# A change to a kernel

A Trainium2 kernel in raw Bass. Each change is traced through the code before it is run; then its result is given, and at the end why.

## The inputs

From the reference program:

~~~python
kernel_name = 'mk_early_fusion_d1_tok_img512_r4_d4a8a2'
~~~

The reference program's inputs, by name, type and shape:

~~~text
x: float32 [4, 128, 112, 112]
txt: float32 [4, 128, 128]
L0_tok_conv_w: float32 [256, 640]
L0_tok_conv_b: float32 [256]
L0_tok_lin_w: float32 [128, 1024]
L0_tok_lin_b: float32 [128]
L0_attn_Wq: float32 [8, 128, 16]
L0_attn_Wk: float32 [8, 128, 16]
L0_attn_Wv: float32 [8, 128, 16]
L0_attn_bq: float32 [8, 16]
L0_attn_bk: float32 [8, 16]
L0_attn_bv: float32 [8, 16]
L0_attn_Wo: float32 [128, 128]
L0_attn_bo: float32 [128]
L0_ffn_Wq: float32 [1024, 128]
L0_ffn_bq: float32 [1024]
L0_ffn_keys: float32 [8, 2, 128, 64]
L0_ffn_w_down_embed: float32 [16384, 128]
L0_ffn_w_up_embed: float32 [16384, 128]
~~~

## The kernel

This version passes the check below. Parts that the changes do not touch are left out, as marked.

~~~python
from contextlib import ExitStack
import concourse.bass as bass
from concourse import mybir
F32 = mybir.dt.float32
BF16 = mybir.dt.bfloat16
U32 = mybir.dt.uint32
ACT = mybir.ActivationFunctionType
ALU = mybir.AluOpType
AX_X = mybir.AxisListType.X
P = 128
B, C, IMG = 4, 128, 112
D = 128
H, E = 8, 16
NP = IMG // 2
NTXT = 128
NTOK = NP * NP + NTXT
NT = -(-NTOK // P)
NPAD = NT * P
Q = 256
# ... lines 20 to 24 left out
KPART = (0, 0, 1, 1, 0, 2)
QPART = (0, 1, 0, 1, 2, 0)
SROWS = len(KPART) * E
# ... lines 28 to 34 left out
TAP_ORDER = sorted(TAPS, key=lambda t: (t[0] not in (0, 1)) or (t[1] not in (0, 1)))
PROWS = 8
NTOKSTEP = NP // PROWS
TSTEP = PROWS * NP
CH = 512
NCH = -(-NTOK // CH)
CW = [min(CH, NTOK - c * CH) for c in range(NCH)]
CT = [-(-w // P) for w in CW]
XCH = NT // 2
PER_R = H * 2 * NCH + 2 * 4
PER_X = H * XCH
WCH = (XCH + 1) // 2
PER_W = H * WCH
PAIR = 16
# ... lines 49 to 67 left out
DOTS_LAG, UPS_LAG = 5, 6
assert sum(R_LEAD) + sum(R_EARLY) == 2 * NCH and sum(D_AT) == sum(SCALE_AT) == QUAD * (sum(UP_AT) + sum(UP_LATE)) == PAIR
# ... lines 70 to 79 stand in the diff
def zero(n):
    return isinstance(n, int) and n == 0
def weighed(g, n):
    if n < 0:
        return g * PER_W - WCH + (n + XCH) // 2 + 1
    return g * PER_W + n // XCH * WCH + n % XCH // 2 + 1
def row_base(g, h):
    if zero(g):
        return h * 2 * NCH
    return g * PER_R - 8 + h * 2 * NCH + 2 * sum(h > at + 1 for heads in SUB_HEADS for at in heads)
def row_bank(g, h, i):
    return (row_base(0 if zero(g) else 1, h) + i) % 3
def sub_bank(a, c4, att):
    return sub_index(1, a, c4, att) % 3
def sub_index(g, a, c4, att):
    if not att:
# ... lines 96 to 99 left out
    for later, at, start in ((1, R_LEAD, sum(R_EARLY)), (2, R_EARLY, 0)):
# ... lines 101 to 108 left out
def dma_count(b, n, per=(NTOKSTEP + 1) // 2, other=NTOKSTEP // 2):
    return 16 * (b * (per if n % 2 == 0 else other) + n // 2 + 1)
class Tally:
    def __init__(self, per):
        self.per, self.base, self.k = per, 0, 0
# ... lines 114 to 120 left out
def early_fusion(nc, x, txt, conv_w, conv_b, lin_wt, lin_b, wq, wk, wv, bq, bk, bvo, wo,
                 ffn_wq, ffn_bq, ffn_keys_t, table, ident, sel_w, sel_v, part_masks, iota8, out):
    with ExitStack() as ctx:
        def sb(name, shape, dt):
            return ctx.enter_context(nc.sbuf_tensor(name, shape, dt))
        def sem(name):
            return ctx.enter_context(nc.semaphore(name))
        kst = sb("key_stack", [P, H, NPAD], BF16)
# ... lines 129 to 132 left out
        qst = sb("query_stack", [P, H, Q], BF16)
        xrow = (qst[:, :, :].rearrange("p h q -> p (h q)").bitcast(F32)
                .rearrange("p (c t d) -> p c t d", c=2, t=4))
        probs = sb("probs", [P, 4, 2 * Q], F32)
# ... lines 137 to 145 left out
        wo_sb = sb("wo_sb", [P, D], F32)
        cols = sb("cols", [P, 4], F32)
# ... lines 148 to 154 stand in the diff
        ones3 = sb("ones3", [3, P], BF16)
        qparts = sb("qparts", [P, 3, Q], BF16)
        shared = sb("shared", [P, 3 * CH // 2], F32)
        parts = shared[:, :].bitcast(BF16).rearrange("p (a n) -> p a n", a=3)
        o_n = shared[:, 0:2 * D].rearrange("p (a d) -> p a d", a=2)
        c_t = shared[:, 2 * D:2 * D + Q]
# ... lines 161 to 170 left out
        o_t = sb("o_t", [P, Q], F32)
# ... lines 172 to 192 left out
        ostage = sb("ostage", [P, 2, D], F32)
        txt_sb = o_t[:, 0:D]
        gflat = gat[:, :, :].rearrange("p a b -> p (a b)")
        cw = gflat[:, 0:1280].rearrange("p (o n) -> p o n", o=2)
        lw = gflat[:, 1280:2304].rearrange("p (k d) -> p k d", k=8)
        fq = gflat[:, 2304:3328].rearrange("p (h d) -> p h d", h=FH)
        fk = gflat[:, 3328:4352].rearrange("p (h e) -> p h e", h=FH)
        fb = gflat[:, 4352:4376].rearrange("p (h r) -> p h r", h=FH)
        cb = gflat[:, 4376:4378]
# ... lines 202 to 213 stand in the diff
        set_act = sem("set_act")
        set_dve = sem("set_dve")
# ... lines 216 to 226 left out
        k_ready = sem("k_ready")
        kf_ready = sem("kf_ready")
# ... lines 229 to 242 stand in the diff
        max_turned = sem("max_turned")
        max_placed = sem("max_placed")
        x_ready = sem("x_ready")
# ... lines 246 to 273 left out
        out_ready = sem("out_ready")
        out_stored = [sem("out_stored0"), sem("out_stored1")]
        dots_done = sem("dots_done")
# ... lines 277 to 283 stand in the diff
            supertile(0, 0, True, False, False, False, True)
            supertile(1, 1, True, True, False, True, True)
# ... lines 286 to 298 left out
        def settled(eng):
            eng.sem_inc(passed[eng], 1)
        block = ctx.enter_context(nc.Block())
        @block.sync
        def _(sp):
            def setup():
                pairs = [
# ... lines 306 to 311 left out
                    (wq_sb[:, :], wq), (wk_sb[:, :], wk), (wv_sb[:, :], wv), (wo_sb[:, :], wo),
# ... lines 313 to 319 stand in the diff
                for dst, src in pairs:
                    sp.dma_start(dst, src).then_inc(const_in, 16)
            def build(b):
                def load_slab(n):
                    i = n % 2
                    if n >= 2:
                        sp.wait_ge(tok_ready, b * NTOKSTEP + n - 1)
                    elif not zero(b):
                        sp.wait_ge(tok_ready, b * NTOKSTEP)
                        sp.wait_ge(pv_done, b * SUP * PER_W)
                    lo, hi = max(0, 2 * PROWS * n - 1), min(IMG, 2 * PROWS * (n + 1) + 1)
# ... lines 331 to 336 stand in the diff
                    sp.wait_ge(out_turned, b * SUP * H)
                sp.dma_start(txt_sb, txt[bass.ds(b, 1), :, :].rearrange("b t d -> (b t) d")).then_inc(txt_in, 16)
                for c in range(NCH):
# ... lines 340 to 361 stand in the diff
        @block.gpsimd
        def _(pool):
            def gather(f, first_f, last_rows):
                for j in range(NPAIR):
# ... lines 366 to 370 left out
                    settled(pool)
                    rows = last_rows if a else P
                    for k in range(PAIR):
                        col = (j % 4) * PAIR + k
                        pool.indirect_dma_start(
                            gat[0:rows, (j % RING) * PAIR + k, :], None, table,
                            bass.IndirectOffsetOnAxis(ap=idx[a][0:rows, col:col + 1], axis=0),
# ... lines 378 to 387 left out
        def _(act):
            def setup():
                act.wait_ge(set_pe, 1)
                for i in range(3):
                    act.activation(w_tap[:, 4 * i:4 * i + 4, :], XB[i][:, :].rearrange("p (t d) -> p t d", d=D),
                                   ACT.Copy).then_inc(set_act, 1)
                act.wait_ge(set_pe, 2)
                ws4 = w_s[:, :].rearrange("p (h c e) -> p h c e", h=FH, c=2)
                for i, bk_ in enumerate((bank[0], bank[1], UP, MISC)):
                    c, hh = i // 2, i % 2
                    act.activation(ws4[:, 4 * hh:4 * hh + 4, c, :], bk_[:, :].rearrange("p (h e) -> p h e", e=NE),
                                   ACT.Copy).then_inc(set_act, 1)
                act.wait_ge(set_pe, 3)
                bs4 = brf[:, 0:FH * 2 * NE].rearrange("p (h c e) -> p h c e", h=FH, c=2)
                for i, bk_ in enumerate((bank[0], bank[1], UP, MISC)):
                    c, hh = i // 2, i % 2
                    act.activation(bs4[:, 4 * hh:4 * hh + 4, c, :], bk_[0:3, :].rearrange("p (h e) -> p h e", e=NE),
                                   ACT.Copy).then_inc(set_act, 1)
            def build(b):
                def tok(n):
# ... lines 408 to 418 stand in the diff
                tok(1)
                for c in range(NCH):
                    w, nt = CW[c], CT[c]
                    if c == NCH - 1:
                        act.wait_ge(txt_ready, b + 1)
                        act.activation(h_t[:, NP * NP:NTOK], XB[2][:, 0:P], ACT.Copy).then_inc(tok_copied, 1)
# ... lines 425 to 428 left out
                    elif not zero(b):
# ... lines 430 to 437 stand in the diff
                    act.activation(h_t[:, c * CH:c * CH + nt * P], XB[2][:, 0:nt * P], ACT.Copy).then_inc(xt_copied, 1)
                    act.wait_ge(k_ready, b * NCH + c + 1)
                    if c or not zero(b):
                        act.wait_ge(kparts_ready, b * NCH + c)
                    act.activation(work_f[:, 0:w], MISC[:, 0:w], ACT.Identity, bias=cols[:, 1:2]).then_inc(kf_ready, 1)
                    act.wait_ge(v_ready, b * NCH + c + 1)
                    full = w // P
                    last = act.activation(v4[:, 4 * c:4 * c + full, :, 0:E],
                                          PV[:, 0:full * P].rearrange("p (t h e) -> p t h e", t=full, e=E), ACT.Copy)
                    if w % P:
                        r = w % P
                        last.then_inc(v_copied, 1)
# ... lines 450 to 456 stand in the diff
                def gexp(j, f):
                    act.wait_ge(z_ready, f * NPAIR + j + 1)
                    act.activation(ge[:, :], gz[:, 2, :], ACT.Exp, scale=-GELU_C).then_inc(e_ready, 1)
                def scale_rows(j, f, i0, n):
                    for k in range(i0, i0 + n):
                        if k == 0:
# ... lines 463 to 472 stand in the diff
                def head_out(n, h):
                    act.wait_ge(pv_done, n * PER_W + (h + 1) * WCH)
                    if not (zero(n) and h == 0):
                        act.wait_ge(out_turned, n * H + h)
                    act.activation(o_t[:, :], PV[:, 0:Q], ACT.Copy).then_inc(ot_ready, 1)
                def heads_copy(n):
# ... lines 479 to 486 stand in the diff
                    busy = sel if h >= UPS_LAG else left
                    done = 0
                    for p in range(XCH):
                        if att:
                            n = h * XCH + p
                            act.wait_ge(x_ready, g * PER_X + n + 1)
                            if not (zero(g) and n < 4):
                                act.wait_ge(pv_done, weighed(g, n - 4))
                            act.activation(probs[:, n % 4, :], SCORES[n % 2][:, :], ACT.Exp, scale=E ** -0.5)\
                                .then_inc(exp_done, 1)
                            if p == 1:
                                if h:
# ... lines 499 to 511 stand in the diff
                                elif ahead:
                                    place_max(g + 1, 0)
                        if sel and h == 1 and p == 3:
                            act.wait_ge(x2_turned, g)
                            act.activation(x2t, MISC[:, 0:Q], ACT.Copy).then_inc(x2t_ready, 1)
# ... lines 517 to 524 left out
                if att and not ahead:
                    head_out(g, H - 1)
                    heads_copy(g)
            schedule(act, setup, build, supertile)
        @block.vector
        def _(dve):
# ... lines 531 to 537 left out
            def setup():
                def step(ins):
                    dve.wait_ge(set_dve, ts(ins.then_inc(set_dve, 1)))
                step(dve.memset(kst[:, :, NTOK:NPAD], 0.0))
                step(dve.memset(kst[SHIFT:P, :, 0:NTOK], 0.0))
                step(dve.memset(kst[SHIFT:SHIFT + 3, :, 0:NTOK], 1.0))
                step(dve.memset(vals_sb[:, :], 0.0))
                step(dve.memset(v4[:, 0:NT - 1, :, E:E + 1], 1.0))
                step(dve.memset(v4[0:NTOK - (NT - 1) * P, NT - 1, :, E:E + 1], 1.0))
                step(dve.memset(h_t[:, NTOK:NPAD], 0.0))
                step(dve.memset(mneg[:, :, :], 0.0))
# ... lines 549 to 555 stand in the diff
                step(dve.tensor_copy(brh, brf))
                step(dve.tensor_scalar(brt, brh, masks[:, 0:1], -1.0, ALU.mult, ALU.mult))
                step(dve.tensor_tensor(brt, brt, brf, ALU.add))
                step(dve.tensor_copy(brh, brt))
                step(dve.tensor_scalar(brf, brh, masks[:, 1:2], -1.0, ALU.mult, ALU.mult))
                step(dve.tensor_tensor(brow[:, :], brf, brt, ALU.add))
                ts.end()
            def split(src, parts, w, tally_step):
                tally_step(dve.tensor_copy(parts[:, 0, 0:w], src))
                tally_step(dve.tensor_tensor(src, src, parts[:, 0, 0:w], ALU.subtract))
                tally_step(dve.tensor_copy(parts[:, 1, 0:w], src))
                return dve.tensor_tensor(parts[:, 2, 0:w], src, parts[:, 1, 0:w], ALU.subtract)
            def rsqrt(n, step):
                v, r, t = ln[:, 0, 0:n], ln[:, 3, 0:n], ln[:, 4, 0:n]
                step(dve.tensor_scalar(v, mv[:, 0:n, 1], EPS, None, ALU.add))
                step(dve.tensor_scalar(lnu[:, 0, 0:n], v.bitcast(U32), 1, None, ALU.logical_shift_right))
                step(dve.tensor_scalar(r.bitcast(U32), lnu[:, 0, 0:n], -1.0, RSQRT_SEED, ALU.mult, ALU.add))
                for _ in range(3):
                    step(dve.tensor_tensor(t, v, r, ALU.mult))
                    step(dve.tensor_tensor(t, t, r, ALU.mult))
                    step(dve.tensor_scalar(t, t, -0.5, 1.5, ALU.mult, ALU.add))
                    step(dve.tensor_tensor(r, r, t, ALU.mult))
            def build(b):
# ... lines 579 to 591 stand in the diff
                    dve.wait_ge(build_dve, tb(last.then_inc(build_dve, 1)))
                    settled(dve)
# ... lines 594 to 602 stand in the diff
                        last = dve.tensor_scalar(xrow[:, c % 2, t, :], hrow[:, c % 2, t, :], mv[:, t, 0:1],
# ... lines 604 to 616 stand in the diff
                    ta.begin(g)
                def step(ins):
                    ins.then_inc(att_dve, 1)
                    fill()
                    dve.wait_ge(att_dve, ta(ins))
# ... lines 622 to 653 left out
                def gelu_arg(j, f):
# ... lines 655 to 659 left out
                    a, c0 = j // 4, (j % 4) * PAIR
# ... lines 661 to 663 left out
                    gelu_step(f, k + 3, dve.tensor_tensor(gz[:, 3, :], x, wn[:, a, c0:c0 + PAIR], ALU.mult))
                def gelu_val(j, f):
# ... lines 666 to 669 left out
                    if j > 1 or not zero(f):
                        dve.wait_ge(row_scaled, f * PER_UP + (j - 1) * PAIR)
                    dve.tensor_tensor(gv[:, j % 2, :], gz[:, 1, :], gz[:, 3, :], ALU.mult).then_inc(val_ready, 1)
                def out_add(a, f):
                    dve.wait_ge(up_done, f * PER_UQ + (a + 1) * 64 // QUAD)
                    if not zero(f):
                        dve.wait_ge(out_stored[a], f * 16)
                    dve.wait_ge(residual_kept, f + 1)
                    dve.tensor_reduce(ostage[:, a, :], UP[:, :].rearrange("p (q d) -> p d q", q=QUAD), AX_X, ALU.add)\
                        .then_inc(up_summed, 1)
                    dve.wait_ge(up_summed, f * 2 + a + 1)
# ... lines 681 to 687 stand in the diff
                    a, c = i // NCH, i % NCH
                    dve.wait_ge(r_ready, row_base(n, h) + i + 1)
                    dve.tensor_reduce(mxp[:, a, c:c + 1], ROWS[row_bank(n, h, i)][:, 0:CW[c]], AX_X, ALU.max).then_inc(r_free, 1)
                def minus_max(n, h, step):
                    dve.wait_ge(r_free, row_base(n, h) + 2 * NCH)
                    step(dve.tensor_reduce(mx[:, 0, :], mxp[:, :, :], AX_X, ALU.max))
                    if not (zero(n) and h == 0):
                        dve.wait_ge(max_turned, n * H + h)
                    step(dve.tensor_scalar(mneg[:, :, 0], mx[:, 0, :], -1.0, None, ALU.mult))
                    dve.scalar_tensor_tensor(out=mneg[:, :, 1], in0=mx[:, 0, :], scalar=-1.0, in1=mneg[:, :, 0],
                                             op0=ALU.mult, op1=ALU.subtract).then_inc(mneg_ready, 1)
                def norm_head(n, h, step):
                    dve.wait_ge(out_turned, n * H + h + 1)
                    o3 = MISC[:, 0:34].rearrange("p (a c) -> p a c", a=2)
                    step(dve.reciprocal(rcp[:, :, :], o3[:, :, E:E + 1]))
                    dve.tensor_tensor(o_n[:, :, h * E:(h + 1) * E], o3[:, :, 0:E], rcp[:, :, :].to_broadcast([P, 2, E]),
# ... lines 704 to 729 left out
                def sub_top(n, a, c4):
                    if c4 == 0:
                        tl.begin(n * 2 + a)
                    dve.wait_ge(r_ready, sub_index(n + 1, a, c4, att) + 1)
# ... lines 734 to 744 left out
                    if c4 == 3:
                        dve.wait_ge(r_free, sub_index(n + 1, a, 3, att) + 1)
# ... lines 747 to 792 left out
                for h in range(H):
# ... lines 794 to 804 left out
                    for p in range(XCH):
# ... lines 806 to 835 left out
                        if left and h == 2 and p == 3:
                            out_add(0, g - 2)
                        if h == 6 and p == 3:
                            if left:
                                out_add(1, g - 2)
                                dve.wait_ge(out_ready, (g - 1) * 2)
# ... lines 842 to 845 left out
                if att:
                    if not ahead:
# ... lines 848 to 850 left out
                settled(dve)
# ... lines 852 to 865 stand in the diff
                    terms = [(pp, s_, o) for pp, s_ in TAPS[tap] for o in range(2)]
                    for i, (pp, s_, o) in enumerate(terms):
                        pe.matmul(XB[n // 4][:, (n % 4) * D:(n % 4 + 1) * D], cw[:, o, s_ * C:(s_ + 1) * C],
                                  lw[:, 2 * pp + o, :], start=(i == 0), stop=(i == len(terms) - 1))
                for k in range(8):
                    last = pe.matmul(PV[:, 0:1], lw[:, k, :], cb[:, k % 2:k % 2 + 1], start=(k == 0), stop=(k == 7))
                last.then_inc(set_pe, 1)
                where = (bank[0], bank[1], UP, MISC)
# ... lines 874 to 886 left out
                pe.wait_ge(set_dve, SETUP_DVE)
            def build(b):
                def tok(n, k0=0, k1=len(TAP_ORDER)):
                    if n >= NTOKSTEP:
                        return
                    if k0 == 0:
                        pe.wait_ge(slab_in[n % 2], dma_count(b, n))
                        if n >= 2:
                            pe.wait_ge(tok_copied, b * (NTOKSTEP + 1) + n - 1)
                    ps = XB[n % 2][:, 0:TSTEP].rearrange("p (i j) -> p i j", j=NP)
                    for k in range(k0, k1):
                        tap = TAP_ORDER[k]
                        dy, dx = tap
                        i0 = 1 if (n == 0 and dy < 0) else 0
                        i1 = PROWS - 1 if (n == NTOKSTEP - 1 and dy > 1) else PROWS
                        j0, j1 = (1 if dx < 0 else 0), (NP - 1 if dx > 1 else NP)
                        r0, c0 = 2 * i0 + dy + 1, 2 * j0 + dx
                        last = pe.matmul(ps[:, i0:i1, j0:j1], w_tap[:, k, :],
                                         slab[n % 2][:, r0:r0 + 2 * (i1 - i0 - 1) + 1:2, c0:c0 + 2 * (j1 - j0 - 1) + 1:2],
# ... lines 906 to 919 stand in the diff
                    pe.wait_ge(exp_done, b * SUP * PER_X)
# ... lines 921 to 923 left out
                tok(0)
                tok(1)
                for c in range(NCH):
                    w, nt = CW[c], CT[c]
# ... lines 928 to 933 left out
                        pe.wait_ge(hrow_ready, b * NCH + c - 1)
# ... lines 935 to 947 stand in the diff
                    for t in range(nt):
                        last = pe.transpose(XB[2][:, t * P:(t + 1) * P], xrow[:, c % 2, t, :], idf[:, :])
# ... lines 950 to 958 stand in the diff
                        pe.matmul(PV[0:m, t * P:(t + 1) * P], tok_cols, wv_sb[:, :], start=True, stop=False)
# ... lines 960 to 969 stand in the diff
                        u = j * PAIR + q * QUAD
                        if u % 64 == 0:
                            if u:
                                pe.wait_ge(up_summed, f * 2 + 1)
                            elif not zero(f):
# ... lines 975 to 978 left out
                                  start=(u % 64 == 0), stop=(u % 64 == 64 - QUAD)).then_inc(up_done, 1)
# ... lines 980 to 991 stand in the diff
                              start=True, stop=True).then_inc(r_ready, 1)
                def sub_chunk(a, c4):
                    pe.wait_ge(r_free, sub_index(g, a, c4, att) - 2)
                    pe.wait_ge(x2t_ready, g)
                    scores = ROWS[sub_bank(a, c4, att)]
# ... lines 997 to 999 left out
                def turn_max(n, h):
                    pe.wait_ge(mneg_ready, n * H + h + 1)
                    for a in range(2):
                        last = pe.matmul(MISC[SHIFT:P, a * P:(a + 1) * P], mneg[:, a, :], idb[:, :], start=True, stop=True)
                    last.then_inc(max_turned, 1)
                def turn_out(n, h):
                    pe.wait_ge(ot_ready, n * H + h + 1)
                    for a in range(2):
                        last = pe.matmul(MISC[:, 17 * a:17 * a + 17], o_t[:, a * P:(a + 1) * P], selv[:, :], start=True, stop=True)
                    last.then_inc(out_turned, 1)
                def turn_heads(n):
                    pe.wait_ge(out_normed, (n + 1) * H)
                    for a in range(2):
                        last = pe.transpose(MISC[:, a * P:(a + 1) * P], o_n[:, a, :], idf[:, :])
                    last.then_inc(heads_turned, 1)
                def project_out(n):
                    pe.wait_ge(heads_copied, n + 1)
                    for a in range(2):
                        pe.matmul(MISC[:, a * P:(a + 1) * P], c_t[:, a * P:(a + 1) * P], wo_sb[:, :], start=True, stop=False)
                        last = pe.matmul(MISC[:, a * P:(a + 1) * P], ones3[:, :], brow[:, FH * 2 * NE + D:], start=False, stop=True)
                    last.then_inc(projected, 1)
                def weigh(m, h, u):
                    if u == 0 and not (zero(m) and h == 0):
                        pe.wait_ge(ot_ready, m * H + h)
                    pe.wait_ge(exp_done, m * PER_X + h * XCH + min(2 * u + 2, XCH))
                    for t in range(4 * u, min(4 * u + 4, NT)):
                        n, k = h * XCH + t // 2, t % 2
                        v0 = (t * H + h) * 17
                        last = pe.matmul(PV[32 * (t % 4):32 * (t % 4) + 32, 0:Q], vals_sb[:, v0:v0 + 32],
                                         probs[:, n % 4, k * Q:(k + 1) * Q], start=(t < 4), stop=(t + 4 >= NT))
# ... lines 1030 to 1049 stand in the diff
                    trail = sel if h > UPS_LAG else left and (h > 0 or taken)
                    udone, late = 0, PAIR // QUAD - sum(UP_LATE)
                    for p in range(XCH):
                        if att:
                            n = h * XCH + p
                            if n >= 2:
                                pe.wait_ge(exp_done, g * PER_X + n - 1)
                            elif not zero(g):
                                pe.wait_ge(exp_done, g * PER_X - (1 if n == 0 else 0))
                            for k in range(2):
                                t = 2 * p + k
                                last = pe.matmul(SCORES[n % 2][:, k * Q:(k + 1) * Q], kst[:, h, t * P:(t + 1) * P], qst[:, h, :],
                                                 start=True, stop=True)
                            last.then_inc(x_ready, 1)
                            for chunk in row_chunks(g, h, p, ahead):
                                row_chunk(*chunk)
# ... lines 1066 to 1074 stand in the diff
                                    elif taken:
# ... lines 1076 to 1085 stand in the diff
                                if p == 7:
                                    project_out(g - 1)
                            if h and p == 4:
# ... lines 1089 to 1102 stand in the diff
                                elif taken:
                                    weigh(g - 1, H - 1, WCH - 2 + p)
                            elif p % 2:
                                weigh(g, h, (p - 3) // 2)
                        if sel and h == 1 and p == 2:
                            pe.wait_ge(x2_ready, g)
                            for a in range(2):
                                last = pe.transpose(MISC[:, a * P:(a + 1) * P], x2n[:, a, :], idf[:, :])
# ... lines 1111 to 1130 left out
def kernel(x, txt, L0_tok_conv_w, L0_tok_conv_b, L0_tok_lin_w, L0_tok_lin_b, L0_attn_Wq, L0_attn_Wk, L0_attn_Wv,
# ... lines 1132 to 1136 left out
    def by_head(w):
        return np.transpose(np.asarray(w), (1, 0, 2)).reshape(D, D)
    sel_w = np.zeros((H, E, H, 4, E), np.float32)
# ... lines 1140 to 1142 left out
    sel_v = np.zeros((P, 17), np.float32)
# ... lines 1144 to 1169 left out
~~~

## The check

Each version is built for the chip and then run in the instruction-level simulator with its race detector on. The run must end, and the outputs must be finite and agree with the reference within bounds. A version can fail by a data race, a semaphore race, a deadlock, NaN or inf, wrong values, a read of memory that it has not written, or a refusal by the build. The simulator fills memory that was never written with NaN and refuses most reads of bytes that still belong to an earlier tile.

## Change 1, to the kernel above

~~~diff
--- before.py
+++ after.py
@@ -70,10 +70,11 @@
 GELU_C = 2.0 * 0.7978845608028654
 RSQRT_SEED = float(0x5F3759DF)
 GELU_DVE = 5
-SETUP_DVE = 18
+SETUP_DVE = 17
 BUILD_DVE = 140
 ATT_DVE = 21
 NORM_DVE = 17
+NPART = len(KPART)
 PREP_DVE = 6
 SEL_DVE = 10
 PICK_DVE = 9
@@ -148,7 +149,6 @@
         brow = sb("brow", [3, FH * 2 * NE + 2 * D], BF16)
         idf = sb("idf", [P, P], F32)
         idb = sb("idb", [P, P], BF16)
-        selw = sb("selw", [P, H, 4 * E], BF16)
         selv = sb("selv", [P, 17], F32)
         masks = sb("masks", [3, 2], F32)
         iot = sb("iot", [P, 8], F32)
@@ -202,12 +202,13 @@
         NB = FH * 2 * NE + 2 * D
         brf = gflat[0:3, 4400:4400 + NB]
         brt = gflat[0:3, 6800:6800 + NB]
-        selw_f = gflat[:, 9200:9200 + H * 4 * E]
         brh = gflat[0:3, 14000:14000 + NB // 2].bitcast(BF16)
         bank = [ctx.enter_context(nc.psum_tensor(f"bank{i}", [P, 512], F32)) for i in range(8)]
         RB, XB, PV, UP, MISC = bank[0:2], bank[2:5], bank[5], bank[6], bank[7]
         ROWS, SCORES = bank[0:3], bank[3:5]
         h_dram = nc.dram_tensor("h_rows", [B * NPAD, D], F32, kind="Internal").ap()
+        k_dram = nc.dram_tensor("k_parts", [2 * P, 3, CH], BF16, kind="Internal").ap()
+        q_dram = nc.dram_tensor("q_parts", [P, 3, Q], BF16, kind="Internal").ap()
         const_in = sem("const_in")
         table_in = sem("table_in")
         set_pe = sem("set_pe")
@@ -229,14 +230,14 @@
         kparts_ready = sem("kparts_ready")
         v_ready = sem("v_ready")
         v_copied = sem("v_copied")
-        place_ready = sem("place_ready")
-        place_dve = sem("place_dve")
-        place_act = sem("place_act")
+        kparts_stored = [sem("kparts_stored0"), sem("kparts_stored1")]
+        k_placed = [sem("k_placed0"), sem("k_placed1")]
+        qparts_stored = sem("qparts_stored")
+        q_placed = sem("q_placed")
         build_dve = sem("build_dve")
         hres_in = sem("hres_in")
         qp_ready = sem("qp_ready")
         qparts_ready = sem("qparts_ready")
-        qp_act = sem("qp_act")
         r_ready = sem("r_ready")
         r_free = sem("r_free")
         mneg_ready = sem("mneg_ready")
@@ -277,7 +278,7 @@
         gelu_dve = sem("gelu_dve")
         x2c_ready = sem("x2c_ready")
         residual_kept = sem("residual_kept")
-        N_CONST = 19
+        N_CONST = 18
         def schedule(eng, setup, build, supertile):
             setup()
             build(0)
@@ -313,7 +314,7 @@
                     (cols[:, 0:1], bq), (cols[:, 1:2], bk), (cols[:, 3:4], lin_b),
                     (brf[:, FH * 2 * NE:], bvo),
                     (idf[:, :], ident),
-                    (selw_f, sel_w), (selv[:, :], sel_v),
+                    (selv[:, :], sel_v),
                     (masks[:, :], part_masks), (iot[:, :], iota8),
                 ]
                 assert len(pairs) == N_CONST, len(pairs)
@@ -331,6 +332,20 @@
                     at = 1 if n == 0 else 0
                     sp.dma_start(slab[i][:, at:at + hi - lo, :],
                                  x[bass.ds(b, 1), :, lo:hi, :].rearrange("b c r w -> (b c) r w")).then_inc(slab_in[i], 16)
+                def store_keys(c):
+                    sp.wait_ge(kparts_ready, b * NCH + c + 1)
+                    settled(sp)
+                    if c >= 2:
+                        sp.wait_ge(k_placed[c % 2], NPART * dma_count(b, c - 2))
+                        settled(sp)
+                    sp.dma_start(k_dram[c % 2 * P:c % 2 * P + P, :, 0:CW[c]], parts[:, :, 0:CW[c]])\
+                        .then_inc(kparts_stored[c % 2], 16)
+                def place_keys(c):
+                    sp.wait_ge(kparts_stored[c % 2], dma_count(b, c))
+                    settled(sp)
+                    for r in range(NPART):
+                        by_head = k_dram[c % 2 * P:c % 2 * P + P, KPART[r], 0:CW[c]].rearrange("(h e) n -> e h n", e=E)
+                        sp.dma_start(kst[r * E:(r + 1) * E, :, c * CH:c * CH + CW[c]], by_head).then_inc(k_placed[c % 2], 16)
                 load_slab(0)
                 load_slab(1)
                 if not zero(b):
@@ -340,22 +355,68 @@
                     if c + 2 < NTOKSTEP:
                         load_slab(c + 2)
                     sp.wait_ge(hrow_ready, b * NCH + c + 1)
+                    settled(sp)
                     rows = h_dram[bass.ds(b * NPAD + c * CH, CT[c] * P), :]
                     sp.dma_start(rows.rearrange("(t p) d -> p t d", p=P), hrow[:, c % 2, 0:CT[c], :])\
                         .then_inc(hrow_stored[c % 2], 16)
+                    if c:
+                        store_keys(c - 1)
+                    if c >= 2:
+                        place_keys(c - 2)
+                store_keys(NCH - 1)
+                place_keys(NCH - 2)
+                place_keys(NCH - 1)
                 sp.wait_ge(hrow_stored[0], dma_count(b, NCH - 1))
+                settled(sp)
                 sp.wait_ge(hrow_stored[1], dma_count(b, NCH - 2))
                 settled(sp)
+                sp.wait_ge(k_placed[0], NPART * dma_count(b, NCH - 1))
+                settled(sp)
+                sp.wait_ge(k_placed[1], NPART * dma_count(b, NCH - 2))
+                settled(sp)
             def supertile(g, s, att, sel, left, taken, ahead):
+                def store_queries(n):
+                    sp.wait_ge(qparts_ready, n + 1)
+                    settled(sp)
+                    sp.dma_start(q_dram[:, :, :], qparts[:, :, :]).then_inc(qparts_stored, 16)
+                def place_queries(n, u):
+                    sp.wait_ge(qparts_stored, (n + 1) * 16)
+                    settled(sp)
+                    if u or not zero(n):
+                        sp.wait_ge(q_placed, (n * 4 + u) * NPART * 16)
+                        settled(sp)
+                    if not zero(n):
+                        sp.wait_ge(x_ready, (n - 1) * PER_X + (2 * u + 2) * XCH)
+                        settled(sp)
+                    for r in range(NPART):
+                        by_head = q_dram[2 * u * E:2 * (u + 1) * E, QPART[r], :].rearrange("(h e) q -> e h q", e=E)
+                        sp.dma_start(qst[r * E:(r + 1) * E, 2 * u:2 * u + 2, :], by_head).then_inc(q_placed, 16)
+                def store_out(a):
+                    sp.wait_ge(out_ready, (g - 2) * 2 + a + 1)
+                    settled(sp)
+                    sp.dma_start(out[bass.ds((g - 2) * Q + a * P, P), :], ostage[:, a, :]).then_inc(out_stored[a], 16)
+                if att and not taken:
+                    store_queries(g)
+                    for u in range(4):
+                        place_queries(g, u)
+                elif att:
+                    place_queries(g, 3)
                 if att:
                     if not zero(g):
                         sp.wait_ge(h1_ready, g)
+                        settled(sp)
                     sp.dma_start(hres[:, :, :], h_dram[bass.ds(g * Q, Q), :].rearrange("(t p) d -> p t d", p=P))\
                         .then_inc(hres_in, 16)
+                if ahead:
+                    store_queries(g + 1)
+                    place_queries(g + 1, 0)
                 if left:
-                    for a in range(2):
-                        sp.wait_ge(out_ready, (g - 2) * 2 + a + 1)
-                        sp.dma_start(out[bass.ds((g - 2) * Q + a * P, P), :], ostage[:, a, :]).then_inc(out_stored[a], 16)
+                    store_out(0)
+                if ahead:
+                    place_queries(g + 1, 1)
+                    place_queries(g + 1, 2)
+                if left:
+                    store_out(1)
             schedule(sp, setup, build, supertile)
             for o in out_stored:
                 sp.wait_ge(o, 16 * G_ALL)
@@ -408,11 +469,6 @@
                     act.wait_ge(tok_ready, b * NTOKSTEP + n + 1)
                     act.activation(h_t[:, n * TSTEP:(n + 1) * TSTEP], XB[n % 2][:, 0:TSTEP], ACT.Identity,
                                    bias=cols[:, 2:3]).then_inc(tok_copied, 1)
-                def place(c):
-                    for h in range(1, H, 2):
-                        act.wait_ge(place_ready, (b * NCH + c) * H + h + 1)
-                        act.activation(kst[0:SROWS, h, c * CH:c * CH + CW[c]], PV[0:SROWS, 0:CW[c]], ACT.Copy)\
-                            .then_inc(place_act, 1)
                 if zero(b):
                     act.wait_ge(set_dve, SETUP_DVE)
                 tok(0)
@@ -430,8 +486,6 @@
                         act.wait_ge(hrow_stored[c % 2], dma_count(b, c) - 16)
                     act.activation(hrow[:, c % 2, 0:nt, :], RB[c % 2][:, 0:nt * P].rearrange("p (t d) -> p t d", d=D),
                                    ACT.Copy).then_inc(hrow_ready, 1)
-                    if c:
-                        place(c - 1)
                     if c + 2 < NTOKSTEP:
                         tok(c + 2)
                     act.wait_ge(xt_ready, b * NCH + c + 1)
@@ -450,7 +504,6 @@
                         last = act.activation(v4[0:r, 4 * c + full, :, 0:E],
                                               PV[0:r, full * P:(full + 1) * P].rearrange("p (h e) -> p h e", e=E), ACT.Copy)
                     last.then_inc(v_copied, 1)
-                place(NCH - 1)
                 act.wait_ge(hrow_stored[0], dma_count(b, NCH - 1))
                 act.wait_ge(hrow_stored[1], dma_count(b, NCH - 2))
             def supertile(g, s, att, sel, left, taken, ahead):
@@ -463,10 +516,6 @@
                             act.wait_ge(val_ready, f * NPAIR + j + 1)
                         row = gat[:, (j % RING) * PAIR + k, D:2 * D]
                         act.activation(row, row, ACT.Copy, scale=gv[:, j % 2, k:k + 1]).then_inc(row_scaled, 1)
-                def place_q(n, u):
-                    act.wait_ge(qp_ready, n * 5 + 2 + u)
-                    act.activation(qst[0:SROWS, 2 * u:2 * u + 2, :],
-                                   MISC[0:SROWS, :].rearrange("p (h q) -> p h q", q=Q), ACT.Copy).then_inc(qp_act, 1)
                 def place_max(n, h):
                     act.wait_ge(max_turned, n * H + h + 1)
                     act.activation(qst[SHIFT:P, h, :], MISC[SHIFT:P, 0:Q], ACT.Copy).then_inc(max_placed, 1)
@@ -479,8 +528,6 @@
                     act.wait_ge(heads_turned, n + 1)
                     act.activation(c_t, MISC[:, 0:Q], ACT.Copy).then_inc(heads_copied, 1)
                 if att and not taken:
-                    for u in range(4):
-                        place_q(g, u)
                     place_max(g, 0)
                 for h in range(H):
                     j, f = ups_of(h, g - 1)
@@ -499,13 +546,8 @@
                                     head_out(g, h - 1)
                                 elif taken:
                                     head_out(g - 1, H - 1)
-                            if taken and h == 0:
-                                if p == 2:
-                                    place_q(g, 3)
-                                if p == 6:
-                                    heads_copy(g - 1)
-                            if ahead and h in (2, 4, 6) and p == 7:
-                                place_q(g + 1, h // 2 - 1)
+                            if taken and h == 0 and p == 6:
+                                heads_copy(g - 1)
                             if p == MAX_AT + 2:
                                 if h < H - 1:
                                     place_max(g, h + 1)
@@ -549,7 +591,6 @@
                 step(dve.memset(ones3[:, :], 1.0))
                 dve.wait_ge(const_in, 16 * N_CONST)
                 step(dve.tensor_copy(idb[:, :], idf[:, :]))
-                step(dve.tensor_copy(selw[:, :, :].rearrange("p h r -> p (h r)"), selw_f))
                 dve.wait_ge(set_pe, 1)
                 step(dve.tensor_tensor(cols[:, 2:3], PV[:, 0:1], cols[:, 3:4], ALU.add))
                 dve.wait_ge(set_act, 11)
@@ -579,13 +620,8 @@
                 tb.begin(b)
                 def step(ins):
                     dve.wait_ge(build_dve, tb(ins.then_inc(build_dve, 1)))
-                def place(c, h):
-                    if c >= 0:
-                        dve.wait_ge(place_ready, (b * NCH + c) * H + h + 1)
-                        dve.tensor_copy(kst[0:SROWS, h, c * CH:c * CH + CW[c]], MISC[0:SROWS, 0:CW[c]]).then_inc(place_dve, 1)
                 for c in range(NCH):
                     w, nt = CW[c], CT[c]
-                    place(c - 1, 0)
                     dve.wait_ge(hrow_ready, b * NCH + c + 1)
                     for t in range(nt):
                         last = dve.bn_stats(st[:, t, :], hrow[:, c % 2, t, :])
@@ -594,9 +630,7 @@
                     for t in range(nt):
                         last = dve.bn_aggr(mv[:, t, :], st[:, t, :])
                     dve.wait_ge(build_dve, tb(last.then_inc(build_dve, 1)))
-                    place(c - 1, 2)
                     rsqrt(nt, step)
-                    place(c - 1, 4)
                     if c >= 2 or not zero(b):
                         dve.wait_ge(xt_ready, b * NCH + c - 1 if c >= 2 else b * NCH)
                     for t in range(nt):
@@ -604,13 +638,12 @@
                                                  ln[:, 3, t:t + 1], ALU.subtract, ALU.mult)
                     last.then_inc(xrow_ready, 1)
                     dve.wait_ge(xrow_ready, b * NCH + c + 1)
-                    place(c - 1, 6)
                     dve.wait_ge(kf_ready, b * NCH + c + 1)
-                    if c or not zero(b):
-                        dve.wait_ge(place_ready, (b * NCH + c) * H)
+                    if c:
+                        dve.wait_ge(kparts_stored[(c - 1) % 2], dma_count(b, c - 1))
                     split(work_f[:, 0:w], parts, w, step).then_inc(kparts_ready, 1)
-                for h in range(0, H, 2):
-                    place(NCH - 1, h)
+                dve.wait_ge(kparts_ready, (b + 1) * NCH)
+                settled(dve)
                 tb.end()
             def supertile(g, s, att, sel, left, taken, ahead):
                 if att:
@@ -681,7 +714,9 @@
                     dve.tensor_tensor(ostage[:, a, :], ostage[:, a, :], h1c[:, a, :], ALU.add).then_inc(out_ready, 1)
                 def query_parts(n):
                     tp.begin(n)
-                    dve.wait_ge(qp_ready, n * 5 + 1)
+                    dve.wait_ge(qp_ready, n + 1)
+                    if not zero(n):
+                        dve.wait_ge(qparts_stored, n * 16)
                     pstep(dve.tensor_scalar(work_f[:, 0:Q], MISC[:, 0:Q], cols[:, 0:1], None, ALU.add))
                     split(work_f[:, 0:Q], qparts, Q, pstep).then_inc(qparts_ready, 1)
                 def reduce(n, h, i):
@@ -852,14 +887,7 @@
             schedule(dve, setup, build, supertile)
         @block.tensor
         def _(pe):
-            def place_parts(ps, c0, parts, w, h, pattern):
-                for j in range(len(pattern) // 2):
-                    a, b = pattern[2 * j:2 * j + 2]
-                    picks = [(E, a)] if a == b else [(2 * E, a), (0, b)]
-                    for i, (at, part) in enumerate(picks):
-                        last = pe.matmul(ps[32 * j:32 * j + 32, c0:c0 + w], selw[:, h, at:at + 2 * E], parts[:, part, 0:w],
-                                         start=(i == 0), stop=(i == len(picks) - 1))
-                return last
+            image = [0]
             def setup():
                 pe.wait_ge(const_in, 16 * N_CONST)
                 for n, tap in enumerate(TAP_ORDER):
@@ -906,14 +934,7 @@
                                          start=(k == 0), stop=(k == len(TAP_ORDER) - 1))
                     if k1 == len(TAP_ORDER):
                         last.then_inc(tok_ready, 1)
-                def place(c, h):
-                    if h == 0:
-                        pe.wait_ge(kparts_ready, b * NCH + c + 1)
-                        pe.wait_ge(v_copied, b * (NCH + 1) + (c + 1 if c < NCH - 1 else NCH + 1))
-                    elif h >= 2:
-                        pe.wait_ge(place_dve if h % 2 == 0 else place_act, (b * NCH + c) * 4 + h // 2)
-                    last = place_parts(MISC if h % 2 == 0 else PV, 0, parts, CW[c], h, KPART)
-                    last.then_inc(place_ready, 1)
+                image[0] = b
                 if zero(b):
                     pe.wait_ge(set_act, 11)
                 else:
@@ -935,13 +956,7 @@
                     for t in range(nt):
                         last = pe.transpose(RB[c % 2][:, t * P:(t + 1) * P], h_t[:, c * CH + t * P:c * CH + (t + 1) * P], idf[:, :])
                     last.then_inc(lnt_ready, 1)
-                    if c == 0:
-                        tok(2)
-                    else:
-                        tok(c + 2, 0, 2)
-                        for h in range(H):
-                            place(c - 1, h)
-                            tok(c + 2, *((2 * h + 2, 2 * h + 4) if h < 2 else (h + 4, h + 5)))
+                    tok(c + 2)
                     pe.wait_ge(xrow_ready, b * NCH + c + 1)
                     if c:
                         pe.wait_ge(xt_copied, b * NCH + c)
@@ -950,9 +965,10 @@
                     last.then_inc(xt_ready, 1)
                     pe.wait_ge(xt_copied, b * NCH + c + 1)
                     if c:
-                        pe.wait_ge(place_dve, (b * NCH + c) * 4)
-                        pe.wait_ge(place_act, (b * NCH + c) * 4)
+                        pe.wait_ge(kf_ready, b * NCH + c)
                     pe.matmul(MISC[:, 0:w], wk_sb[:, :], h_t[:, c * CH:c * CH + w], start=True, stop=True).then_inc(k_ready, 1)
+                    if c:
+                        pe.wait_ge(v_copied, b * (NCH + 1) + c)
                     for t in range(nt):
                         m = min(P, w - t * P)
                         tok_cols = h_t[:, c * CH + t * P:c * CH + t * P + m]
@@ -960,10 +976,8 @@
                         last = pe.matmul(PV[0:m, t * P:(t + 1) * P], ones3[:, 0:m], brow[:, FH * 2 * NE:FH * 2 * NE + D],
                                          start=False, stop=True)
                     last.then_inc(v_ready, 1)
-                for h in range(H):
-                    place(NCH - 1, h)
-                pe.wait_ge(place_dve, (b + 1) * NCH * 4)
-                pe.wait_ge(place_act, (b + 1) * NCH * 4)
+                pe.wait_ge(kf_ready, (b + 1) * NCH)
+                pe.wait_ge(v_copied, (b + 1) * (NCH + 1))
             def supertile(g, s, att, sel, left, taken, ahead):
                 def ups(j, f, k0, n):
                     for q in range(k0, k0 + n):
@@ -980,12 +994,12 @@
                 def project(n, s):
                     pe.matmul(MISC[:, 0:Q], wq_sb[:, :], h_t[:, bass.ds(s * Q, Q)], start=True, stop=True)\
                         .then_inc(qp_ready, 1)
-                def place_q(n, u):
-                    for i in range(2):
-                        last = place_parts(MISC, i * Q, qparts, Q, 2 * u + i, QPART)
-                    last.then_inc(qp_ready, 1)
-                def row_chunk(n, h, i):
+                def row_chunk(n, h, i, keys_of=None):
                     a, c = i // NCH, i % NCH
+                    if i == 0 and h % 2 == 0:
+                        pe.wait_ge(q_placed, (n * 4 + h // 2 + 1) * NPART * 16)
+                    if keys_of is not None and a == 0:
+                        pe.wait_ge(k_placed[c % 2], NPART * dma_count(keys_of, c))
                     if not (zero(n) and h == 0 and i < 3):
                         pe.wait_ge(r_free, row_base(n, h) + i - 2)
                     pe.matmul(ROWS[row_bank(n, h, i)][:, 0:CW[c]], qst[0:SROWS, h, a * P:(a + 1) * P], kst[0:SROWS, h, c * CH:c * CH + CW[c]],
@@ -1030,20 +1044,14 @@
                     last.then_inc(pv_done, 1)
                 if att and not taken:
                     project(g, s)
-                    pe.wait_ge(qparts_ready, g + 1)
-                    for u in range(4):
-                        place_q(g, u)
-                        pe.wait_ge(qp_act, g * 4 + u + 1)
                     for i in range(2 * NCH):
-                        row_chunk(g, 0, i)
+                        row_chunk(g, 0, i, image[0])
                     turn_max(g, 0)
                     for i in range(sum(R_EARLY)):
                         row_chunk(g, 1, i)
                 for h in range(H):
                     if att:
                         pe.wait_ge(max_placed, g * H + h + 1)
-                    if att and ahead and h == H - 1:
-                        pe.wait_ge(qp_act, (g + 1) * 4 + 3)
                     j, f = ups_of(h, g - 1)
                     jt, ft = ups_of(h - 1, g - 1) if h else ups_of(H - 1, g - 2)
                     busy = sel if h >= UPS_LAG else left
@@ -1066,9 +1074,7 @@
                             if h < H - 1 or ahead:
                                 nn, nh = (g, h + 1) if h < H - 1 else (g + 1, 0)
                                 if p == MAX_AT + 2:
-                                    if ahead and h in (2, 4, 6):
-                                        pe.wait_ge(qp_act, (g + 1) * 4 + h // 2)
-                                    elif ahead and h == 1:
+                                    if ahead and h == 1:
                                         pe.wait_ge(qparts_ready, g + 2)
                                     elif h:
                                         pe.wait_ge(out_normed, g * H + h)
@@ -1076,10 +1082,7 @@
                                         pe.wait_ge(h1_summed, g)
                                     turn_max(nn, nh)
                             if h == 0 and taken:
-                                if p == 1:
-                                    place_q(g, 3)
                                 if p == 3:
-                                    pe.wait_ge(qp_act, g * 4 + 4)
                                     turn_out(g - 1, H - 1)
                                 if p == 6:
                                     turn_heads(g - 1)
@@ -1089,14 +1092,9 @@
                                 if h == 1 and sel:
                                     pe.wait_ge(x2t_ready, g)
                                 turn_out(g, h - 1)
-                            if ahead and h in (1, 2, 4, 6) and p == 6:
+                            if ahead and h == 1 and p == 6:
                                 pe.wait_ge(out_normed, g * H + h)
-                                if h == 1:
-                                    project(g + 1, s + 1)
-                                else:
-                                    if h == 2:
-                                        pe.wait_ge(qparts_ready, g + 2)
-                                    place_q(g + 1, h // 2 - 1)
+                                project(g + 1, s + 1)
                             if p < 2:
                                 if h:
                                     weigh(g, h - 1, WCH - 2 + p)
~~~

### Trace

1. The hunks in order.
 - Constants: `SETUP_DVE` goes from 18 to 17, and `NPART = len(KPART)` = 6.
 - `selw` and `selw_f` go. DRAM `k_dram [256,3,512]` and `q_dram [128,3,256]` come.
 - Semaphores: `place_*` and `qp_act` go; `kparts_stored[2]`, `k_placed[2]`, `qparts_stored` and `q_placed` come. `N_CONST` becomes 18.
 - SP: `store_keys`, `place_keys`, `store_queries`, `place_queries` and `store_out`.
 - ACT: `place` and `place_q` go.
 - DVE: the selw copy and `place` go. `split` waits on `kparts_stored`, and `query_parts` on `qp_ready >= n+1` and `qparts_stored`.
 - PE: `place_parts`, `place` and `place_q` go. Whole `tok(c + 2)`, waits on `kf_ready` and `v_copied`, and waits on `q_placed` and `k_placed` in `row_chunk` come; the MISC waits change.

2. Constants. NTOK = 3136+128 = 3264, NCH = 7, the last CW = 192, NTOKSTEP = 7, NT = 26, XCH = 13, PER_X = 104. One DVE setup step is removed, so 18-1 = 17. One pair is removed, so 19-1 = 18. `dma_count(b, n)` uses 4 evens and 3 odds per image, which fits chunks 0..6.

3. Shapes. Does the head layout survive? Source `k_dram[.., KPART[r], 0:w]` is [128,w], rearranged `"(h e) n -> e h n"` to [16,8,w]. The destination `kst[r*16:(r+1)*16, :, ...]` is [16,8,w]. Six of them cover partitions 0..95 = SROWS. The old pattern put part `pattern[2j]` in the first 16 rows of block j and `pattern[2j+1]` in the next, which is KPART[r] by row group. Queries: 32 rows of `q_dram` give [16,2,256] into `qst[.., 2u:2u+2, :]`. Both sides are bf16, and the destination partitions come from dim 0 with a contiguous last dim, so the DMAs are legal.

4. Key store and `parts`. Split c overwrites `parts`; for c=1 it waits `kparts_stored[0] >= 16`, for c=6 in image 0 `kparts_stored[1] >= 48`. The last store of an image is read through `k_placed`, which PE awaits before the rows that lead to any write of `o_n` or `c_t`. At c=0 of the next image that chain already stands, and `kf_ready` follows PE's reads of `o_n` and `c_t` in its queue.

5. `k_dram` halves. Store c=2 overwrites half 0, which place 0 reads. It waits `k_placed[0] >= 6*16 = 96`, all six reads. Store 6 waits 6*48 = 288. Image b+1 starts after both `k_placed` totals (384 and 288 for image 0). The same waits keep six increments of chunk c from mixing with those of c+2, so the counts are unambiguous.

6. Could the build deadlock? In iteration c SP needs `hrow_ready` for c and then `kparts_ready` for c-1. Split c-1 needs store c-2, issued in SP iteration c-1. ACT's `kf` for c needs `kparts_ready` of c-1, and PE `tok(c+2)` needs slab c+2, loaded at the top of SP iteration c. Each need points to an earlier chunk or to an earlier point of the same iteration, so no cycle forms.

7. PSUM in the build. MISC is rewritten after `kf_ready >= b*7+c`, PV after `v_copied >= b*8+c`, and the end waits for `(b+1)*8`, counting the last chunk's two increments. In the first tile of an image, `project` writes MISC and `turn_max` rewrites it. Between them `row_chunk(g,0,0)` waits `q_placed`, which follows store, `qparts_ready` and DVE's read. That closes.

8. MISC in later heads. With `place_q` gone, `turn_max` at h=2,4,6 falls to `pe.wait_ge(out_normed, g * H + h)`, which covers `turn_out` at p=4. At h=1 it waits `qparts_ready >= g+2`. At h=0 `turn_out(g-1, H-1)` comes after `max_placed`, so the last MISC reader is done.

9. `qst` overwrite. `place_queries(n,u)` waits `x_ready >= (n-1)*104 + (2u+2)*13`. For n=1, u=0 that is 26: scores of heads 0 and 1 finished, and their row chunks precede them in PE's queue. For u=3 it is 104, the whole tile. The alias `xrow` is last read by transposes that precede `project`. Closed.

10. SP order in a tile: `place_queries(g,3)`, hres, `store_queries(g+1)`, place 0, `store_out(0)`, places 1 and 2, `store_out(1)`. `out_ready` values come at h=2 and h=6 on DVE, and head 6 of tile g is first needed about two heads ahead, at h=4 or later. No cycle shows. The body of `row_chunks` is left out in part.

11. `q_dram` overwrite, the query twin of step 5. Which wait lets `store_queries(g+1)` write all of `q_dram` after `place_queries(g,3)` has read it? Take g=0, s=0, ahead. SP issues six reads of `q_dram[96:128, QPART[r], :]` for u=3, raising `q_placed` from 288 to 384. It then starts the hres load and calls `store_queries(1)`, whose only wait is `qparts_ready >= 2`. The DMA writes `q_dram[:, :, :]`, partitions 96..127 included. The wait `q_placed >= (1*4+0)*96 = 384` stands in `place_queries(1,0)`, after the store has been issued.

12. Does another engine close it indirectly? `qparts_ready` = 2 comes from DVE `query_parts(1)`, which waits `qp_ready >= 2` and `qparts_stored >= 16`. The latter says store 0 landed and nothing about reads. `qp_ready` = 2 comes from PE `project` at h=1, p=6. Before that PE awaits `q_placed` for heads 0, 2 and possibly 4 (96, 192, 288). The value 384 belongs to `row_chunk(g,6,0)`, which runs ahead by at most the next two heads, so at h=4. ACT and DVE never wait on `q_placed`. No path carries the six completions to the store.

13. Does the shared SP queue order them? The Trainium skill's DMA page, under "Two DMAs through the same engine are not ordered", says nothing orders DMAs across the 16 engines and offers the completion semaphore as the ordering. Its guarantee that an earlier descriptor has finished reading holds only within one queue of one engine. The place spreads 16 rows over engines while the store spreads 128, so the same bytes fall to different engines. The pair stays open, and it repeats in taken tiles, where `place_queries(g,3)` opens the tile.

14. Weighing. The key path, `qst`, `qparts`, MISC and PV are each held by a wait. The DRAM staging buffer for queries has a write after read that nothing orders, in the first tile that looks ahead. Simulated timing would probably let the reads finish long before head 1 ends, so values should stay right, but a detector that goes by ordering should report it. No earlier fault was found. The forecast is a data race on `q_dram`; what remains doubtful is whether the detector treats same-queue DMAs as ordered.

Verdict before the run: it fails with a data race (chance of passing: 27 in 100).

### Result

The version failed with a data race.

~~~text
RaceCondition: Single-core race (core 0)
WRITE(q_parts) without proper synchronization with prior op READ(q_parts) that updates q_placed to 384, but this WRITE only waited on q_placed >= 288. Both are SDMA packets (numbered per (queue, engine) ring, over the whole run, in the order their producers registered them): prior is packets on HWDGE queue of SP (qSPDynamicHW) engines 0,1,2,3,4,5,6,7,8,9,10,11,12,13,14,15 (#106 on engine 0); current is packets on HWDGE queue of SP (qSPDynamicHW) engines 0,1,2,3,4,5,6,7,8,9,10,11,12,13,14,15 (#108 on engine 0): the two DMAs spray these bytes over their engines differently (or the simulator does [cut]
Prior Instruction I-239 :  SP DMACopy out=[dt.bfloat16@query_stack_set+165376:[[2048, 16], [256, 2], [1, 256]]] in=[dt.bfloat16@q_parts_set+73728:[[768, 16], [12288, 2], [1, 256]]] queue=qSPDynamicHW mode=Copy oob_is_err=True cce_op=AluOpType.bypass single_packet=False ant_dge_precooked=True  update:S[q_placed]+=16
Current Instruction I-243 :  SP DMACopy out=[dt.bfloat16@q_parts_set:[[768, 128], [1, 768]]] in=[dt.bfloat16@qparts_set:[[768, 128], [1, 768]]] queue=qSPDynamicHW mode=Copy oob_is_err=True cce_op=AluOpType.bypass single_packet=False ant_dge_precooked=True  update:S[qparts_stored]+=16
~~~

## Trying a fix

Steps 11 to 13 found this: I-239 is a u=3 read of `q_parts` that raises `q_placed` to 384; I-243 is the store of `store_queries(1)`, covered only by the earlier 288 wait. The store itself must wait for all `n * 4 * NPART` reads.

~~~diff
--- before.py
+++ after.py
@@ -379,4 +379,7 @@
                     sp.wait_ge(qparts_ready, n + 1)
                     settled(sp)
+                    if not zero(n):
+                        sp.wait_ge(q_placed, n * 4 * NPART * 16)
+                        settled(sp)
                     sp.dma_start(q_dram[:, :, :], qparts[:, :, :]).then_inc(qparts_stored, 16)
                 def place_queries(n, u):
~~~

For n=1 the store now waits for 1*4*6*16 = 384, the full count of tile 0's reads, and later tiles scale alike. All counted DMAs are issued earlier on SP and need nothing from this store, so no cycle arises; `place_queries(n, 0)` already waits for the same value. The key halves already have such a wait. The remaining risk is a second fault hidden behind the first, in later tiles or images, where some lines are left out. Chance of passing: 76 in 100.

The patched version passed the check.

The patch cures the fault: the passing run confirms that the six u=3 reads complete before the next store starts, and it met no second fault. The patched version was not run on a chip. Given up is only an overlap of the store with those reads. The same wait in `place_queries(n, 0)` now adds nothing for n above 0. The printed lines show no other place to mend.

## Why change 1 failed

The rule that decides is in the Trainium skill's page on DMA: nothing orders DMAs across the 16 engines, and the completion semaphore is the ordering.

Before the change there was no buffer in DRAM for the parts, and PE's queue protected the parts. In a taken tile `place_q(g, 3)` read `qparts` in head 0, before `project(g + 1, s + 1)` in head 1, whose `qp_ready` DVE awaited before it rewrote the parts.

By the page's rule a chip has the same unordered pair. There the late reads of heads 6 and 7 could take query parts of the next tile. That was not tried on a chip, and the work of more than a head between the reads and the store makes it look improbable.

The trace in hindsight. Steps 11 to 13 decided it, and they hold.

Step 8 leaves something out. It says of h=0 that the turn comes "after `max_placed`, so the last MISC reader is done". At `turn_out(g-1, H-1)` PE has waited `max_placed` for head 0, which covers the earlier turn in MISC; that much is right. But `turn_max` at p=`MAX_AT + 2` of a taken tile is held by `h1_summed`, which the step omits.

Step 4's "that chain already stands" and step 10's head timing rested in part on left-out lines; the patched version ran without a fault there, in the simulator only. The result settles step 14's doubt: the detector does not take the shared SP queue as order when the spray differs.

To carry over. When a change stages data through a reused buffer with DMAs, on one queue or on several, check that each overwrite is issued only after the last reads of the old contents have completed, by a wait of its own or through a chain of waits. A wait that stands after the overwrite is too late. A shared queue orders the write after an earlier read only for bytes that both DMAs move in the same ring, that is, in one queue of one engine.
